# A change to a kernel

A Trainium2 kernel in raw Bass. Each change is traced through the code before it is run; then its result is given, and at the end why.

## The inputs

The reference program's inputs, by name, type and shape:

~~~text
x: float32 [64, 32, 256]
ctx_768: float32 [64, 257, 192]
L0_xattn_Wq: float32 [256, 256]
L0_xattn_bq: float32 [256]
L0_xattn_Wk: float32 [192, 256]
L0_xattn_bk: float32 [256]
L0_xattn_Wv: float32 [192, 256]
L0_xattn_bv: float32 [256]
L0_xattn_Wo: float32 [256, 256]
L0_xattn_bo: float32 [256]
L0_attn_Wq: float32 [256, 256]
L0_attn_bq: float32 [256]
L0_attn_Wk: float32 [256, 256]
L0_attn_bk: float32 [256]
L0_attn_Wv: float32 [256, 256]
L0_attn_bv: float32 [256]
L0_attn_Wo: float32 [256, 256]
L0_attn_bo: float32 [256]
L0_ffn_w_shared_in: float32 [256, 512]
L0_ffn_w_shared_out: float32 [256, 256]
L0_ffn_w1_shared: float32 [256, 512]
L0_ffn_w2: float32 [8, 256, 256]
L0_ffn_w_gate: float32 [256, 8]
L0_ffn_gate_bias: float32 [8]
~~~

## The kernel

This version passes the check below. Parts that the changes do not touch are left out, as marked.

~~~python
import concourse.bass as bass
from concourse import mybir
from contextlib import ExitStack
f32 = mybir.dt.float32
f32r = mybir.dt.float32r
ALU = mybir.AluOpType
ACT = mybir.ActivationFunctionType
AX = mybir.AxisListType
B, T, D = 64, 32, 256
S, C = 257, 192
H, HD = 16, 16
P = 128
TOK = B * T
NT = TOK // P
G = P // T
NG = B // G
HG = P // T
NHG = H // HG
DC = D // P
KT = 2
E, HID = 8, 256
# ... lines 22 to 27 left out
def perceiver_kernel(nc, x, ctx, xwq, xbq, xwk, xbk, xwv, xbv, xwo, xbo, awq, abq, awk, abk, awv, abv,
                     awo, abo, w_in, w_out, w1, w2, w_gate, gate_bias, out):
    stack = ExitStack()
    with stack:
        def sb(name, shape, dt=f32, on=stack):
            return on.enter_context(nc.sbuf_tensor(name, shape, dt))
        def sem(name, on=stack):
            return on.enter_context(nc.semaphore(name))
        pb = stack.enter_context(nc.psum_tensor("pb", [P, 8, 512], f32))
        ident = sb("ident", [P, P])
# ... lines 38 to 52 left out
        raw_in = sem("raw_in")
        ROWS = (slice(0, 64), slice(64, P))
        RAW_LOADS = 13
        def apart(eng):
            eng.nop(nofuse=True)
        cross = ExitStack()
        with cross:
            def sc(name, shape, dt=f32):
                return sb(name, shape, dt, cross)
# ... lines 62 to 70 left out
            CXl = [sc(f"CXl{k}", [P, 2, KT, P]) for k in range(2)]
            CXh = [sc(f"CXh{k}", [P, KT, 2, C - P]) for k in range(2)]
            ctx_in = [sem(f"ctx_in{k}", cross) for k in range(2)]
            ctx_v = ctx[:, 0:KT * P, :].rearrange("b (p t) c -> b p t c", t=KT)
            LOADS = 64
            def load_context(sp, n, k):
                for x in range(2):
                    src = ctx_v[n * 2 + x] if isinstance(n, int) else ctx_v[bass.ds(n * 2 + x, 1)].rearrange("a p t c -> p (a t) c")
                    sp.dma_start(CXl[k][:, x], src[:, :, 0:P]).then_inc(ctx_in[k], 16)
                    sp.dma_start(CXh[k][:, :, x], src[:, :, P:C]).then_inc(ctx_in[k], 16)
            pro = ExitStack()
            with pro:
# ... lines 83 to 103 left out
                x_in = [sem(f"x_in{b}", pro) for b in range(4)]
                wq_in, kv_in, bias_in, cl_in = (sem(n, pro) for n in ("wq_in", "kv_in", "bias_in", "cl_in"))
                consts, const_step = (sem(n, pro) for n in ("consts", "const_step"))
                stats, aggr, eps_added, rstd_ready, shift_step, xn_dve, xn_act, bq_scaled = (
                    sem(n, pro) for n in ("stats", "aggr", "eps_added", "rstd_ready", "shift_step", "xn_dve", "xn_act", "bq_scaled"))
                xt_done, xt_hi, xt_lo, q_done, q_hi, q_lo = (
                    sem(n, pro) for n in ("xt_done", "xt_hi", "xt_lo", "q_done", "q_hi", "q_lo"))
                wq_hi, wq_lo, kv_hi, kv_lo = (sem(n, pro) for n in ("wq_hi", "wq_lo", "kv_hi", "kv_lo"))
                cl_t, cl_hi, cl_lo, left_k, left_v, kl_hi, kl_lo = (
                    sem(n, pro) for n in ("cl_t", "cl_hi", "cl_lo", "left_k", "left_v", "kl_hi", "kl_lo"))
                x_v = x.rearrange("b t d -> (b t) d").rearrange("(n p) d -> p n d", p=P)
                with nc.Block() as block:
                    @block.sync
                    def _(sp):
                        sp.dma_start(X[:, 0:4, :], x_v[:, 0:4, :]).then_inc(x_in[0], 16)
                        sp.dma_start(wqraw[:], xwq.rearrange("(c p) n -> p c n", p=P)).then_inc(wq_in, 16)
                        for b in range(1, 4):
                            sp.dma_start(X[:, 4 * b:4 * b + 4, :], x_v[:, 4 * b:4 * b + 4, :]).then_inc(x_in[b], 16)
                        for k, w in enumerate((xwk, xwv)):
                            sp.dma_start(kvraw[:, k, 0, :], w[0:P, :]).then_inc(kv_in, 16)
                            sp.dma_start(kvraw[0:64, k, 1, :], w[P:C, :]).then_inc(kv_in, 16)
                            sp.dma_start(kvraw[64:P, k, 1, :], w[P:C, :]).then_inc(kv_in, 16)
                        sp.dma_start(ctxl[:], ctx[:, LAST, :]).then_inc(cl_in, 16)
# ... lines 127 to 129 left out
                    def _(pool):
# ... lines 131 to 153 left out
                        for b in range(4):
# ... lines 155 to 160 left out
                            nc.gpsimd.tensor_tensor(shift[:, t], mean_var[:, t, 0], rstd[:, t], ALU.mult).then_inc(shift_step, 1)
                            pool.wait_ge(shift_step, 2 * b + 1)
                            nc.gpsimd.tensor_scalar(shift[:, t], shift[:, t], -1.0, None, ALU.mult).then_inc(shift_step, 1)
                    @block.scalar
                    def _(act):
# ... lines 166 to 171 left out
                        def split_x(b):
                            for c in range(DC):
                                act.wait_ge(xt_done, 2 * b + c + 1)
                                nc.scalar.activation(xTh[:, c, 512 * b:512 * b + 512], pb[:, 2 * (b % 2) + c, :],
                                                     ACT.Copy).then_inc(xt_hi, 1)
# ... lines 177 to 182 left out
                        nc.scalar.activation(WQh[:], wqraw[:], ACT.Copy, scale=-SCALE).then_inc(wq_hi, 1)
# ... lines 184 to 194 left out
                        nc.scalar.activation(KVh[:], kvraw[:], ACT.Copy).then_inc(kv_hi, 1)
                        act.wait_ge(cl_t, 1)
                        nc.scalar.activation(CL[:, 0, :], pb[:, 6, 0:B], ACT.Copy)
                        nc.scalar.activation(CL[0:64, 2, :], pb[0:64, 6, B:2 * B], ACT.Copy).then_inc(cl_hi, 1)
# ... lines 199 to 209 left out
                    def _(dve):
# ... lines 211 to 225 left out
                        def split_x(b):
                            for c in range(DC):
                                dve.wait_ge(xt_hi, 2 * b + c + 1)
                                nc.vector.tensor_tensor(xTl[:, c, 512 * b:512 * b + 512], pb[:, 2 * (b % 2) + c, :],
                                                        xTh[:, c, 512 * b:512 * b + 512].bitcast(f32),
                                                        ALU.subtract).then_inc(xt_lo, 1)
                        def split_q(b):
                            for co in range(DC):
                                dve.wait_ge(q_hi, 2 * b + co + 1)
                                nc.vector.scalar_tensor_tensor(QTl[:, co, 512 * b:512 * b + 512], pb[:, 4 + co, :], bq4[:, co:co + 1],
                                                               QTh[:, co, 512 * b:512 * b + 512].bitcast(f32),
                                                               ALU.add, ALU.subtract).then_inc(q_lo, 1)
                        statistics(0)
                        dve.wait_ge(wq_hi, 1)
                        nc.vector.scalar_tensor_tensor(WQl[:], wqraw[:], -SCALE, WQh[:].bitcast(f32), ALU.mult, ALU.subtract).then_inc(wq_lo, 1)
# ... lines 241 to 246 left out
                        nc.vector.tensor_scalar(bq4[:], bq[:], -SCALE, None, ALU.mult).then_inc(bq_scaled, 1)
# ... lines 248 to 260 left out
                        nc.vector.tensor_tensor(CL[0:64, 3, :], pb[0:64, 6, B:2 * B], CL[0:64, 2, :].bitcast(f32),
                                                ALU.subtract).then_inc(cl_lo, 1)
# ... lines 263 to 275 left out
                    def _(pe):
# ... lines 277 to 306 left out
                        nc.tensor.transpose(pb[0:64, 6, B:2 * B], ctxl[:, P:C], ident[0:B, 0:B]).then_inc(cl_t, 1)
# ... lines 308 to 326 left out
            NP = B // 2
            TR = [sc(f"TR{k}", [P, 2, 3 * KT * P], f32r) for k in range(2)]
            KR = [sc(f"KR{k}", [P, DC, 2, 2, SP_], f32r) for k in range(2)]
            VR = [sc(f"VR{k}", [P, 2, KT, D]) for k in range(2)]
            QB = [sc(f"QB{k}", [P, 2, DC, HG, T], f32r) for k in range(2)]
            SC = [sc(f"SC{k}", [P, NHG, S]) for k in range(2)]
            PR = [sc(f"PR{k}", [P, NHG, S]) for k in range(2)]
            PTs = [sc(f"PTs{k}", [P, KT, NHG * P]) for k in range(2)]
            PL = sc("PL", [P, NHG, G])
            neg_max = [sc(f"neg_max{k}", [P, NHG]) for k in range(2)]
            sums = [sc(f"sums{k}", [P, NHG, 2]) for k in range(2)]
# ... lines 338 to 357 stand in the diff
            def over_pairs(eng, step):
                for j in range(2):
                    step(0, j, j)
                with eng.Fori(1, NG - 1) as i:
                    for j in range(2):
                        step(i, j, i * 2 + j)
                for j in range(2):
                    step(NG - 1, j, (NG - 1) * 2 + j)
            def before(p, n):
                return not isinstance(p, int) or p < n
            def after(p, n):
                return not isinstance(p, int) or p > n
            with nc.Block() as block:
                @block.sync
                def _(sp):
                    sp.dma_start(xwo_raw, xwo.rearrange("(c p) n -> p c n", p=P)).then_inc(wo_in, 16)
                    sp.dma_start(xbo_rows[:], xbo.rearrange("(a n) -> a n", a=1).broadcast_to([P, D])).then_inc(wo_in, 16)
                    for k, w in enumerate((awq, awk, awv, awo)):
                        sp.dma_start(aw_raw[:, k], w.rearrange("(o p) n -> p o n", p=P)).then_inc(raw_in, 16)
                    for k, w in enumerate((w_in, w1)):
                        sp.dma_start(wi_raw[:, :, k, :], w.rearrange("(c p) n -> p c n", p=P)).then_inc(raw_in, 16)
                    for row in (0, 32):
                        sp.dma_start(abo_raw[row:row + 1, :], abo.rearrange("(a n) -> a n", a=1)).then_inc(raw_in, 16)
                    with nc.allow_non_contiguous_dma(reason="biases, one element per partition"):
                        for k, b in enumerate((xbv, abq, abk, abv)):
                            sp.dma_start(bcol[:, k, :], b.rearrange("(c p) -> p c", p=P)).then_inc(raw_in, 16)
# ... lines 384 to 390 stand in the diff
                            src = w2_v[i:i + 1] if isinstance(i, int) else w2_v[bass.ds(i, 1)]
                            sp.dma_start(w2_raw(i), src.rearrange("a p n -> p a n")).then_inc(w2_in, 16)
                    over_pairs(sp, step)
                @block.gpsimd
                def _(pool):
                    for k in range(2):
                        last_i = nc.gpsimd.memset(KR[k][:, :, :, :, S:SP_].bitcast(f32), 0.0)
                    last_i.then_inc(pads, 1)
                    def queries(b, k):
                        reach(pool, s_done, (b - 1) * 2)
# ... lines 401 to 415 left out
                    def spread(i):
# ... lines 417 to 420 left out
                        nc.gpsimd.tensor_tensor(RST[:], sid, recip[:].rearrange("p g b -> p (g b)").unsqueeze(2).broadcast_to([P, NHG * G, T]),
                                                ALU.mult).then_inc(rst_ready, 1)
                        pool.wait_ge(pl_copied, i * 4 + 4)
                        nc.gpsimd.tensor_tensor(PST[:], sid, PL[:].rearrange("p g b -> p (g b)").unsqueeze(2).broadcast_to([P, NHG * G, T]),
                                                ALU.mult).then_inc(pst_ready, 1)
                    queries(0, 0)
                    last_keys(0, 0)
                    def step(i, j, p):
# ... lines 429 to 440 left out
                        if j == 1:
                            pool.wait_ge(w2_in, i * 16 + 16)
                            apart(pool)
                            raw = w2_raw(i)
                            nc.gpsimd.tensor_copy(W2h[:, bass.ds(i, 1), :], raw).then_inc(w2_hi, 1)
                            pool.wait_ge(w2_hi, i + 1)
                            apart(pool)
                            nc.gpsimd.tensor_tensor(W2l[:, bass.ds(i, 1), :], raw, W2h[:, bass.ds(i, 1), :].bitcast(f32), ALU.subtract)
                            pool.wait_ge(wo_in, 32)
                            xt = X[:, bass.ds(i, 1), :]
                            nc.gpsimd.tensor_tensor(xt, xt, xbo_rows[:].unsqueeze(1), ALU.add)
                            if isinstance(i, int) and i == 0:
                                nc.gpsimd.tensor_copy(XWOh[:], xwo_raw).then_inc(wo_hi, 1)
                                pool.wait_ge(wo_hi, 1)
                                nc.gpsimd.tensor_tensor(XWOl[:], xwo_raw, XWOh[:].bitcast(f32), ALU.subtract)
                    over_pairs(pool, step)
                    last_probabilities(B - 1, 1, 3)
# ... lines 458 to 466 stand in the diff
                        for c in range(DC):
                            nc.scalar.activation(KR[k][:, c, 0, :, 0:LAST], psK[c].rearrange("p (x n) -> p x n", x=2), ACT.Identity,
                                                 bias=bk[:, c:c + 1]).then_inc(k_hi, 1)
                    def values(n, k):
                        act.wait_ge(v_done, n + 1)
                        reach(act, pv_done, (n - 1) * 2)
                        for x in range(2):
                            last = nc.scalar.activation(VR[k][:, x].rearrange("p t n -> p (t n)"), psP[x], ACT.Copy)
                        last.then_inc(v_evac, 1)
                    def exponentials(b, k, n, par, gs):
                        for g in gs:
                            act.wait_ge(clipped, b * 4 + g + 1)
                            if g == 0:
                                reach(act, pt_done, b - 1)
                                reach(act, pl_copied, b - 1)
                            if g == 0 and k == 0:
                                reach(act, recip_done, n - 1)
                            nc.scalar.activation(PR[k][:, g, :], SC[k][:, g, :], ACT.Exp, bias=neg_max[k][:, g:g + 1], scale=-1.0,
                                                 accum_out=sums[par][:, g, k:k + 1]).then_inc(exp_done, 1)
                    def weights(b, k, kts):
                        reach(act, pv_done, b - 1)
# ... lines 488 to 496 stand in the diff
                        if after(p, 0):
                            exponentials(a - 1, 1, p - 1, 1 - j, (2, 3))
# ... lines 499 to 522 stand in the diff
                                                       KR[k][:, c, 0, :, 0:LAST].bitcast(f32), ALU.add, ALU.subtract).then_inc(k_lo, 1)
                    def clip(b, k, c):
                        dve.wait_ge(s_done, b * 2 + c + 1)
                        reach(dve, exp_done, (b - 1) * 4)
                        for r in range(2):
                            g = 2 * c + r
                            nc.vector.tensor_scalar(SC[k][:, g, :], psS[r][:, 0:S], -CLAMP, CLAMP, ALU.max, ALU.min,
                                                    accum_out=neg_max[k][:, g:g + 1]).then_inc(clipped, 1)
                    def weights(b, k):
                        reach(dve, pv_done, b - 1)
                        dve.wait_ge(pt_done, b + 1)
                        nc.vector.tensor_copy(PTs[k][:, 1, :], psP[1]).then_inc(pt_dve, 1)
                    def reciprocals(n, k, i):
                        dve.wait_ge(exp_done, n * 8 + 8)
                        if k == 0:
                            reach(dve, rst_ready, i)
                        nc.vector.reciprocal(recip[:, :, 2 * k:2 * k + 2], sums[k][:]).then_inc(recip_done, 1)
                    def finish_first(i):
                        o = psO.rearrange("p (cb e q) -> p cb e q", e=2, q=T)
                        dve.wait_ge(rt_done, i + 1)
                        vl = VLT[:, :, bass.ds(i * G, G)].unsqueeze(3).broadcast_to([P, DC, G, T])
                        nc.vector.tensor_tensor(parts[0][:].rearrange("p (c b) q -> p c b q", c=DC),
                                                psM[:, 0:DC * P].rearrange("p (c b q) -> p c b q", c=DC, b=G), vl, ALU.mult).then_inc(fin_step, 1)
                        dve.wait_ge(fin_step, i * 3 + 1)
                        nc.vector.scalar_tensor_tensor(parts[1][:], o[:, :, 0, :], pair_mask[:, 0:1], parts[0][:],
                                                       ALU.mult, ALU.add).then_inc(fin_step, 1)
                    def finish_odd(i):
                        o = psO.rearrange("p (cb e q) -> p cb e q", e=2, q=T)
                        dve.wait_ge(fin_step, i * 3 + 2)
                        nc.vector.scalar_tensor_tensor(parts[0][:], o[:, :, 1, :], pair_mask[:, 1:2], parts[1][:],
# ... lines 553 to 565 stand in the diff
                        if j == 1 and after(i, 0):
                            finish_odd(i - 1)
                        if after(p, 0):
                            weights(a - 2, 0)
                        clip(a, 0, 1)
                        if after(p, 0):
# ... lines 572 to 586 stand in the diff
                    weights(B - 2, 0)
                    reciprocals(NP - 1, 1, NG)
                    weights(B - 1, 1)
                    finish_first(NG - 1)
                    finish_odd(NG - 1)
# ... lines 592 to 617 stand in the diff
                            for h in ((0, 1), (1, 0))[phase]:
                                c = h ^ phase
                                last = nc.tensor.matmul(psK[c], KV[w][ROWS[h], 0, 0, c * P:c * P + P], TR[k][ROWS[h], t, LOW],
                                                        start=(phase, m) == (0, 0), stop=False, skip_group_check=True)
                        for m, (w, t) in enumerate(PASSES):
                            for h in ((0, 1), (1, 0))[phase]:
                                c = h ^ phase
                                last = nc.tensor.matmul(psK[c][:, h * KT * P:h * KT * P + KT * P], KV[w][ROWS[h], 0, 1, c * P:c * P + P],
                                                        TR[k][ROWS[h], t, HIGH:HIGH + KT * P], start=False, stop=(phase, m) == (1, 2),
                                                        skip_group_check=True)
                        last.then_inc(k_done if phase else k_crossed, 1)
                    def value_low(k, kt, swapped):
                        for m, (w, t) in enumerate(PASSES):
                            for h in range(2):
                                x = h ^ swapped
                                o = (x * KT + kt) * P
                                last = nc.tensor.matmul(psP[x][:, D * kt:D * kt + D], TR[k][ROWS[h], t, o:o + P], KV[w][ROWS[h], 1, 0, :],
                                                        start=(swapped, kt, m) == (1, 0, 0), stop=(swapped, kt, m) == (0, KT - 1, 2),
                                                        skip_group_check=True)
                        return last
                    def value_high(k, kt):
                        for m, (w, t) in enumerate(PASSES):
                            for x in range(2):
                                o = HIGH + kt * P
                                nc.tensor.matmul(psP[x][:, D * kt:D * kt + D], TR[k][ROWS[x], t, o:o + P], KV[w][ROWS[x], 1, 1, :],
# ... lines 643 to 649 stand in the diff
                            value_low(k, 1, 1).then_inc(v_crossed, 1)
                        else:
                            pe.wait_ge(v_crossed, n + 1)
                            for kt in range(KT):
                                value_high(k, kt)
                            value_low(k, 0, 0)
                            value_low(k, 1, 0).then_inc(v_done, 1)
                    def scores(b, x, n, k, c):
                        pe.wait_ge(k_lo, n * 2 + c + 1)
# ... lines 659 to 667 left out
                    def transpose_weights(b, k, phase):
                        if phase == 0:
                            pe.wait_ge(exp_done, b * 4 + 4)
                        else:
                            pe.wait_ge(pt_crossed, b + 1)
# ... lines 673 to 678 left out
                        last.then_inc(pt_done if phase else pt_crossed, 1)
                    def weigh(k, par, j):
                        for kt in range(KT):
                            for c in range(DC):
                                o = (c * G + j) * 64
                                for jj in range(4):
                                    r = slice(32 * jj, 32 * jj + 32)
                                    last = nc.tensor.matmul(psO[r, o:o + 64], VR[par][:, k, kt, c * P + 32 * jj:c * P + 32 * jj + 32],
                                                            PTs[k][:, kt, (c * 4 + jj) * 64:(c * 4 + jj) * 64 + 64],
# ... lines 688 to 697 stand in the diff
                                rhs = rst[:].rearrange("p (c e b) q -> p e c (b q)", c=DC, e=2)[:, par]
# ... lines 699 to 716 stand in the diff
                            pe.wait_ge(v_evac, p + 1)
                            transpose_weights(a - 2, 0, 0)
                        scores(a, 0, p, j, 1)
                        if after(p, 0):
                            transpose_weights(a - 2, 0, 1)
                        if more:
                            keys(p + 1, 1 - j, 1)
                        if after(p, 0):
                            pe.wait_ge(pt_act, p * 2 - 1)
                            pe.wait_ge(pt_dve, p * 2 - 1)
                            transpose_weights(a - 1, 1, 0)
                            if j == 1:
                                reach(pe, fin_step, i * 3)
                            weigh(0, 1 - j, 0 if j else 2)
# ... lines 731 to 748 stand in the diff
                    pe.wait_ge(v_evac, NP)
                    transpose_weights(B - 2, 0, 0)
                    transpose_weights(B - 2, 0, 1)
                    pe.wait_ge(pt_act, NP * 2 - 1)
                    pe.wait_ge(pt_dve, NP * 2 - 1)
                    transpose_weights(B - 1, 1, 0)
                    weigh(0, 1, 2)
                    transpose_weights(B - 1, 1, 1)
# ... lines 757 to 763 stand in the diff
        WGh, WGl = sb("WGh", [P, DC, E], f32r), sb("WGl", [P, DC, E], f32r)
        bias_rows = sb("bias_rows", [P, D], f32r)
        ones_row = sb("ones_row", [P, P], f32r)
        decay = sb("decay", [P, T])
        KTm = sb("KTm", [P, DC, TOK])
        V = OT[:].rearrange("p t c n -> p t (c n)")
        def split_mm(o, pairs, start=True, stop=True):
            n = len(pairs)
            for a, (lhs, rhs) in enumerate(pairs):
# ... lines 773 to 777 left out
        cols, cols_i = sb("cols", [P, E]), sb("cols_i", [P, E], mybir.dt.int32)
# ... lines 779 to 793 left out
        F = {n: sem("f_" + n) for n in names}
# ... lines 795 to 831 left out
        def exponentials(act, t):
            wait(act, "shift_ready", t + 1)
            wait(act, "prob_ready", t)
            nc.scalar.activation(expo[:], shifted[:], ACT.Exp).then_inc(F["exp_done"], 1)
# ... lines 836 to 840 left out
        def probabilities(pool, t):
            wait(pool, "prec_ready", t + 1)
            wait(pool, "probT_ready", t)
            nc.gpsimd.tensor_tensor(prob[:], expo[:], prec[:].unsqueeze(2).broadcast_to([P, H, T]),
                                    ALU.mult).then_inc(F["prob_ready"], 1)
# ... lines 846 to 852 left out
        with blk:
# ... lines 854 to 861 left out
            (o_hi, o_lo, y_done, x1_ready, st_ready, mv_ready, ve_ready, rs_ready, xn_done, tr_done, tr_hi, tr_lo,
             p_done, p_evac, bq4_ready, cols_step) = (sem("a_" + n, blk) for n in (
# ... lines 864 to 869 left out
            (ws_in, wg_in, dist_step, awt_done, wi_hi, wi_lo, aw_hi, aw_lo, s_g_hi, rows_zero) = (sem("w_" + n, blk) for n in (
                 "ws_in", "wg_in", "dist_step", "awt_done", "wi_hi", "wi_lo", "aw_hi", "aw_lo", "s_g_hi", "rows_zero"))
            with nc.Block() as block:
                @block.sync
                def _(sp):
                    sp.dma_start(ws_raw[:], w_out.rearrange("(c p) n -> p c n", p=P)).then_inc(ws_in, 16)
                    sp.dma_start(wg_raw[:], w_gate.rearrange("(c p) n -> p c n", p=P)).then_inc(wg_in, 16)
# ... lines 877 to 882 left out
                def _(act):
# ... lines 884 to 907 left out
                    for k in range(4):
                        act.wait_ge(awt_done, k + 1)
                        nc.scalar.activation(AWh[:, k], pb[:, 4 + k, :].rearrange("p (c n) -> p c n", c=DC), ACT.Copy).then_inc(aw_hi, 1)
                    for c in range(DC):
                        nc.scalar.activation(WIh[:, c], wi_raw[:, c], ACT.Copy).then_inc(wi_hi, 1)
                    def step(k, first, last):
                        if not last and not first:
                            split_o(k + 1)
                        if first:
                            act.wait_ge(ws_in, 16)
                            nc.scalar.activation(WSh[:], ws_raw[:], ACT.Copy).then_inc(s_g_hi, 1)
                            act.wait_ge(wg_in, 16)
                            nc.scalar.activation(WGh[:], wg_raw[:], ACT.Copy).then_inc(s_g_hi, 1)
                            act.wait_ge(rows_zero, 1)
                            nc.scalar.activation(bias_rows[0:1], abo_raw[0:1], ACT.Copy)
                            nc.scalar.activation(abo_hi[32:33], abo_raw[32:33], ACT.Copy).then_inc(s_g_hi, 1)
# ... lines 924 to 928 left out
                        for c in range(DC):
# ... lines 930 to 932 left out
                            nc.scalar.activation(bh[:, c, :], pb[:, 4 + c, :], ACT.Copy).then_inc(tr_hi, 1)
# ... lines 934 to 938 left out
                def _(dve):
                    dve.wait_ge(raw_in, 16 * RAW_LOADS)
                    nc.vector.tensor_scalar(bq4[:], bcol[:, 1, :], SCALE, None, ALU.mult).then_inc(bq4_ready, 1)
                    def split_o(k):
                        for c in range(DC):
                            dve.wait_ge(o_hi, k * 2 + c + 1)
                            nc.vector.scalar_tensor_tensor(ol[:, c, :].rearrange("p (t n) -> p t n", n=P), OT[:, bass.ds(k * 4, 4), c, :],
                                                           bcol[:, 0, c:c + 1], oh[:, c, :].bitcast(f32).rearrange("p (t n) -> p t n", n=P),
                                                           ALU.add, ALU.subtract).then_inc(o_lo, 1)
                    def split_in(k):
                        dve.wait_ge(aw_hi, k + 1)
                        nc.vector.tensor_tensor(AWl[:, k], pb[:, 4 + k, :].rearrange("p (c n) -> p c n", c=DC),
                                                AWh[:, k].bitcast(f32), ALU.subtract).then_inc(aw_lo, 1)
                    split_o(0)
                    def step(k, first, last):
# ... lines 954 to 970 left out
                        for t in range(4):
                            nc.vector.tensor_scalar(xnb[:, t, :].unsqueeze(1), X[:, bass.ds(k * 4 + t, 1), :], mv[:, t, 0:1],
                                                    rs[:, t:t + 1], ALU.subtract, ALU.mult).then_inc(xn_done, 1)
                        if not last:
                            split_o(k + 1)
                        for c in range(DC):
                            dve.wait_ge(tr_hi, k * 2 + c + 1)
                            nc.vector.tensor_tensor(bl[:, c, :], pb[:, 4 + c, :], bh[:, c, :].bitcast(f32),
                                                    ALU.subtract).then_inc(tr_lo, 1)
                        if first:
# ... lines 981 to 983 left out
                            nc.vector.tensor_tensor(WIl[:, 1], wi_raw[:, 1], WIh[:, 1].bitcast(f32), ALU.subtract).then_inc(wi_lo, 1)
# ... lines 985 to 1003 left out
                def _(pool):
                    def step(k, first, last):
# ... lines 1006 to 1016 left out
                        if first:
                            pool.wait_ge(wi_hi, 1)
                            pool.wait_ge(o_lo, 4)
                            nc.gpsimd.tensor_tensor(WIl[:, 0], wi_raw[:, 0], WIh[:, 0].bitcast(f32), ALU.subtract).then_inc(wi_lo, 1)
                    nc.gpsimd.memset(ones_row[:].bitcast(f32), 1.0)
                    nc.gpsimd.memset(bias_rows[:].bitcast(f32), 0.0).then_inc(rows_zero, 1)
                    nc.gpsimd.iota(ii[:], pattern=[[T, G], [1, T]], base=0, channel_multiplier=-1).then_inc(dist_step, 1)
# ... lines 1024 to 1026 left out
                    nc.gpsimd.affine_select(out=dist[1][:], in_=dist[0][:], compare_op=ALU.is_ge, fill=MASKED, base=0,
                                            pattern=[[-T, G], [-1, T]], channel_multiplier=1).then_inc(dist_step, 1)
                    pool.wait_ge(dist_step, 3)
                    nc.gpsimd.affine_select(out=dist[2][:], in_=dist[1][:], compare_op=ALU.is_ge, fill=0.0, base=0,
                                            pattern=[[-T, G], [0, T]], channel_multiplier=1).then_inc(dist_step, 1)
                    pool.wait_ge(dist_step, 4)
                    nc.gpsimd.affine_select(out=dist[3][:], in_=dist[2][:], compare_op=ALU.is_ge, fill=0.0, base=T - 1,
                                            pattern=[[T, G], [0, T]], channel_multiplier=-1).then_inc(dist_step, 1)
# ... lines 1035 to 1095 left out
        with fin:
# ... lines 1097 to 1131 left out
            with nc.Block() as block:
                @block.sync
                def _(sp):
                    out_v = out.rearrange("b t d -> (b t) d").rearrange("(n p) d -> n p d", p=P)
                    with sp.Fori(0, NT) as t:
                        sp.wait_ge(F["tile_done"], t + 1)
                        sp.dma_start(out_v[bass.ds(t, 1)].rearrange("a p n -> p a n"), X[:, bass.ds(t, 1), :]).then_inc(F["stored"], 16)
                    sp.wait_ge(F["stored"], 16 * NT)
                @block.gpsimd
                def _(pool):
# ... lines 1142 to 1155 left out
                    def step(s, par):
# ... lines 1157 to 1163 left out
                        if prepares(s) and not starts(s):
                            wait(pool, "s_done", u)
                            for c in range(DC):
                                block_keys(s + 2, par, c).then_inc(F["kb_ready"], 1)
# ... lines 1168 to 1179 left out
                def _(act):
# ... lines 1181 to 1191 left out
                    def step(s, par):
                        u = s + 1
                        if hides(s):
                            wait(act, "kt_done", s + 1)
                            wait(act, "l_done", s * 2)
                            nc.scalar.activation(gh[:], psG[:, 0:D].rearrange("p (c t) -> p c t", c=DC), ACT.Copy).then_inc(F["g_hi"], 1)
# ... lines 1198 to 1215 left out
                        if hides(s):
# ... lines 1217 to 1219 left out
                            nc.scalar.activation(HTh[par][:], psG.rearrange("p (a c t) -> p a c t", a=2, c=DC), ACT.Copy).then_inc(F["ht_hi"], 1)
# ... lines 1221 to 1226 left out
                def _(dve):
                    def accumulate(t, par, m, halves=(0, 1)):
                        xt = X[:, bass.ds(t, 1), :]
                        wait(dve, "ex_done", t * 5 + m + 1)
                        bank = 6 + (m + par) % 2
                        if m == 0:
                            wait(dve, "x2_ready", t + 1)
                            nc.vector.tensor_tensor(xt, pb[:, bank, 0:D].unsqueeze(1), xt, ALU.add).then_inc(F["acc_chain"], 1)
                            return
                        wait(dve, "gw_ready", t + 1)
                        for h in halves:
                            e = 2 * (m - 1) + h
                            wait(dve, "acc_chain", t * ACC + m + h)
                            nc.vector.scalar_tensor_tensor(xt, pb[:, bank, D * h:D * h + D].unsqueeze(1), gw[par][:, e:e + 1], xt,
                                                           ALU.mult, ALU.add).then_inc(F["acc_chain"], 1)
                    def silu_half(s, a):
                        wait(dve, "th_done", s * 2 + a + 1)
                        nc.vector.scalar_tensor_tensor(half[:, a, :], th[:, a, :], 1.0, pb[:, 4 + a, 0:HID], ALU.add, ALU.mult).then_inc(F["half_ready"], 1)
                    def hidden(s, a):
# ... lines 1246 to 1248 left out
                        nc.vector.scalar_tensor_tensor(hid[:, a, :], half[:, a, :], 0.5, pb[:, 4 + a, HID:2 * HID],
                                                       ALU.mult, ALU.mult).then_inc(F["hid_ready"], 1)
                    def step(s, par):
                        u, po = s + 1, 1 - par
                        if hides(s):
                            wait(dve, "g_hi", s + 1)
                            nc.vector.tensor_tensor(gl[:], psG[:, 0:D].rearrange("p (c t) -> p c t", c=DC), gh[:].bitcast(f32),
                                                    ALU.subtract).then_inc(F["g_lo"], 1)
# ... lines 1257 to 1270 left out
                        if hides(s):
# ... lines 1272 to 1276 left out
                            nc.vector.tensor_scalar(gprob[:], gexp[:], grec[:], None, ALU.mult).then_inc(F["gprob_ready"], 1)
# ... lines 1278 to 1341 left out
                def _(pe):
                    def experts(t, par, units):
                        wait(pe, "ht_lo", t + 1)
                        for m in units:
# ... lines 1346 to 1348 left out
                            bank = 6 + (m + par) % 2
# ... lines 1350 to 1429 left out
~~~

## The check

Each version is built for the chip and then run in the instruction-level simulator with its race detector on. The run must end, and the outputs must be finite and agree with the reference within bounds. A version can fail by a data race, a semaphore race, a deadlock, NaN or inf, wrong values, a read of memory that it has not written, or a refusal by the build. The simulator fills memory that was never written with NaN and refuses most reads of bytes that still belong to an earlier tile.

## Change 1, to the kernel above

~~~diff
--- before.py
+++ after.py
@@ -338,20 +338,22 @@
             recip = sc("recip", [P, NHG, G])
             RST, PST = sc("RST", [P, NHG * G, T]), sc("PST", [P, NHG * G, T])
             parts = [sc(f"part{k}", [P, DC * G, T]) for k in range(2)]
+            recip_rows = sc("recip_rows", [P, DC * P])
             xwo_raw = OT[:, NT - DC:NT].rearrange("p t c n -> p t (c n)")
             def w2_raw(i):
                 return OT[:, bass.ds(i, 1)].rearrange("p t c n -> p t (c n)")
             names = ("t_done", "t_hi", "t_lo", "k_done", "k_hi", "k_lo", "q_ready", "key_ready", "v_done", "v_evac",
                      "s_done", "clipped", "m_free", "exp_done", "pl_copied", "pt_done", "pt_act",
                      "pt_dve", "pv_done", "recip_done", "rst_ready", "pst_ready", "rt_done", "fin_step",
-                     "w2_in", "w2_hi", "wo_in", "wo_hi", "pads", "k_crossed", "v_crossed", "pt_crossed", "t_crossed")
+                     "w2_in", "w2_hi", "wo_in", "wo_hi", "pads", "k_crossed", "v_crossed", "pt_crossed", "m_copied")
             (t_done, t_hi, t_lo, k_done, k_hi, k_lo, q_ready, key_ready, v_done, v_evac, s_done, clipped,
              m_free, exp_done, pl_copied, pt_done, pt_act, pt_dve, pv_done, recip_done, rst_ready, pst_ready,
-             rt_done, fin_step, w2_in, w2_hi, wo_in, wo_hi, pads, k_crossed, v_crossed, pt_crossed, t_crossed) = (sem(n, cross) for n in names)
-            psK, psP, psS, psO, psM = (pb[:, 0, :], pb[:, 1, :]), (pb[:, 2, :], pb[:, 3, :]), (pb[:, 4, :], pb[:, 5, :]), pb[:, 6, :], pb[:, 7, :]
-            psT = pb[:, 0:2, 0:3 * P]
+             rt_done, fin_step, w2_in, w2_hi, wo_in, wo_hi, pads, k_crossed, v_crossed, pt_crossed, m_copied) = (sem(n, cross) for n in names)
+            psK, psP, psS, psO, psM = (pb[:, 0, :], pb[:, 1, :]), (pb[:, 2, :], pb[:, 3, :]), (pb[:, 4, :], pb[:, 5, :]), pb[:, 6, :], pb[:, 0, :]
+            psT = pb[:, 7, :]
             w2_v = w2.rearrange("e (c p) n -> (e c) p n", p=P)
             LOW, HIGH = slice(0, 2 * KT * P), 2 * KT * P
+            CHANNELS = ((LOW, psT), (slice(HIGH, HIGH + KT * P), psT[:, 0:KT * P]))
             def reach(eng, s, value):
                 if not isinstance(value, int) or value > 0:
                     eng.wait_ge(s, value)
@@ -384,7 +386,7 @@
                     sp.dma_start(gate_b[:], gate_bias.rearrange("(a n) -> a n", a=1).broadcast_to([P, E])).then_inc(raw_in, 16)
                     def step(i, j, p):
                         if before(p, NP - 2):
-                            sp.wait_ge(t_done, p + 1)
+                            sp.wait_ge(t_done, p * 2 + 2)
                             load_context(sp, p + 2, j)
                         if j == 0:
                             reach(sp, w2_hi, i)
@@ -458,9 +460,14 @@
                     spread(NG - 1)
                 @block.scalar
                 def _(act):
-                    def context_hi(n, k):
-                        act.wait_ge(t_done, n + 1)
-                        nc.scalar.activation(TR[k][:, 0, :].rearrange("p (a n) -> p a n", a=2), psT, ACT.Copy).then_inc(t_hi, 1)
+                    def context_hi(n, k, part):
+                        cols, ps = CHANNELS[part]
+                        act.wait_ge(t_done, n * 2 + part + 1)
+                        nc.scalar.activation(TR[k][:, 0, cols], ps, ACT.Copy).then_inc(t_hi, 1)
+                    def reciprocal_rows(i):
+                        act.wait_ge(rt_done, i + 1)
+                        reach(act, m_free, i)
+                        nc.scalar.activation(recip_rows[:], psM[:, DC * P:2 * DC * P], ACT.Copy).then_inc(m_copied, 1)
                     def keys_hi(n, k):
                         act.wait_ge(k_done, n + 1)
                         reach(act, s_done, (n - 1) * 4)
@@ -488,9 +495,11 @@
                         act.wait_ge(pt_done, b + 1)
                         for kt in kts:
                             nc.scalar.activation(PTs[k][:, kt, :], psP[kt], ACT.Copy).then_inc(pt_act, 1)
-                    context_hi(0, 0)
+                    context_hi(0, 0, 0)
+                    context_hi(0, 0, 1)
+                    context_hi(1, 1, 0)
                     keys_hi(0, 0)
-                    context_hi(1, 1)
+                    context_hi(1, 1, 1)
                     def step(i, j, p):
                         a = p * 2
                         values(p, j)
@@ -499,24 +508,28 @@
                             weights(a - 2, 0, (0,))
                         if before(p, NP - 1):
                             keys_hi(p + 1, 1 - j)
-                        exponentials(a, 0, p, j, (0,))
                         if after(p, 0):
                             weights(a - 1, 1, (0,))
-                        exponentials(a, 0, p, j, (1,))
+                        exponentials(a, 0, p, j, (0,))
                         if before(p, NP - 2):
-                            context_hi(p + 2, j)
-                        exponentials(a, 0, p, j, (2, 3))
+                            context_hi(p + 2, j, 0)
+                        exponentials(a, 0, p, j, (1, 2, 3))
+                        if before(p, NP - 2):
+                            context_hi(p + 2, j, 1)
                         exponentials(a + 1, 1, p, j, (0, 1))
+                        if j == 0 and after(i, 0):
+                            reciprocal_rows(i - 1)
                     over_pairs(act, step)
                     exponentials(B - 1, 1, NP - 1, 1, (2, 3))
                     weights(B - 2, 0, (0,))
                     weights(B - 1, 1, (0,))
+                    reciprocal_rows(NG - 1)
                 @block.vector
                 def _(dve):
-                    def context_lo(n, k):
-                        dve.wait_ge(t_hi, n + 1)
-                        nc.vector.tensor_tensor(TR[k][:, 1, :].rearrange("p (a n) -> p a n", a=2), psT,
-                                                TR[k][:, 0, :].bitcast(f32).rearrange("p (a n) -> p a n", a=2), ALU.subtract).then_inc(t_lo, 1)
+                    def context_lo(n, k, part):
+                        cols, ps = CHANNELS[part]
+                        dve.wait_ge(t_hi, n * 2 + part + 1)
+                        nc.vector.tensor_tensor(TR[k][:, 1, cols], ps, TR[k][:, 0, cols].bitcast(f32), ALU.subtract).then_inc(t_lo, 1)
                     def keys_lo(n, k, c):
                         dve.wait_ge(k_hi, n * 2 + c + 1)
                         nc.vector.scalar_tensor_tensor(KR[k][:, c, 1, :, 0:LAST], psK[c].rearrange("p (x n) -> p x n", x=2), bk[:, c:c + 1],
@@ -553,13 +566,16 @@
                                                        ALU.mult, ALU.add).then_inc(fin_step, 1)
                     def finish_scale(i):
                         dve.wait_ge(fin_step, i * 3 + 3)
+                        dve.wait_ge(m_copied, i + 1)
                         nc.vector.tensor_tensor(OT[:, bass.ds(i, 1), :, :].rearrange("p a c t -> p (a c t)"),
-                                                parts[0][:].rearrange("p cb q -> p (cb q)"), psM[:, DC * P:2 * DC * P],
+                                                parts[0][:].rearrange("p cb q -> p (cb q)"), recip_rows[:],
                                                 ALU.mult).then_inc(m_free, 1)
-                    context_lo(0, 0)
+                    context_lo(0, 0, 0)
+                    context_lo(0, 0, 1)
+                    context_lo(1, 1, 0)
                     for c in range(DC):
                         keys_lo(0, 0, c)
-                    context_lo(1, 1)
+                    context_lo(1, 1, 1)
                     def step(i, j, p):
                         a = p * 2
                         clip(a, 0, 0)
@@ -572,15 +588,18 @@
                             reciprocals(p - 1, 1 - j, i)
                         if before(p, NP - 1):
                             keys_lo(p + 1, 1 - j, 0)
-                            keys_lo(p + 1, 1 - j, 1)
                         if after(p, 0):
                             weights(a - 1, 1)
                         clip(a + 1, 1, 0)
+                        if before(p, NP - 2):
+                            context_lo(p + 2, j, 0)
+                        if before(p, NP - 1):
+                            keys_lo(p + 1, 1 - j, 1)
                         if j == 1 and after(i, 0):
                             finish_scale(i - 1)
+                        clip(a + 1, 1, 1)
                         if before(p, NP - 2):
-                            context_lo(p + 2, j)
-                        clip(a + 1, 1, 1)
+                            context_lo(p + 2, j, 1)
                         if j == 0 and after(i, 0):
                             finish_first(i - 1)
                     over_pairs(dve, step)
@@ -592,26 +611,24 @@
                     finish_scale(NG - 1)
                 @block.tensor
                 def _(pe):
-                    def transpose_context(n, k, loads, phase):
-                        if phase == 0:
-                            pe.wait_ge(ctx_in[k], loads)
-                            reach(pe, k_lo, n * 2)
-                        else:
-                            pe.wait_ge(t_crossed, n + 1)
-                        apart(pe)
-                        tiles = [CXl[k][:, x, t, :] for x in range(2) for t in range(KT)]
-                        tiles += [CXh[k][:, t].rearrange("p x c -> p (x c)") for t in range(KT)]
-                        for m in range(3):
-                            for h in range(2):
-                                bank = h ^ phase
-                                o = psT[:, bank, m * P + 64 * h:m * P + 64 * h + 64]
-                                last = nc.tensor.transpose(o, tiles[3 * bank + m][ROWS[h]], ident[ROWS[h], ROWS[h]])
-                        last.then_inc(t_done if phase else t_crossed, 1)
+                    def transpose_low(n, k, loads):
+                        pe.wait_ge(ctx_in[k], loads)
+                        reach(pe, t_lo, n * 2)
+                        for x in range(2):
+                            for t in range(KT):
+                                o = (x * KT + t) * P
+                                last = nc.tensor.transpose(psT[:, o:o + P], CXl[k][:, x, t, :], ident[:])
+                        last.then_inc(t_done, 1)
+                    def transpose_high(n, k):
+                        pe.wait_ge(t_lo, n * 2 + 1)
+                        for t in range(KT):
+                            last = nc.tensor.transpose(psT[:, t * P:t * P + P], CXh[k][:, t].rearrange("p x c -> p (x c)"), ident[:])
+                        last.then_inc(t_done, 1)
                     PASSES = ((0, 0), (0, 1), (1, 0))
                     KV = (KVh, KVl)
                     def keys(n, k, phase):
                         if phase == 0:
-                            pe.wait_ge(t_lo, n + 1)
+                            pe.wait_ge(t_lo, n * 2 + 2)
                         else:
                             pe.wait_ge(k_crossed, n + 1)
                         for m, (w, t) in enumerate(PASSES):
@@ -643,7 +660,7 @@
                                                  start=False, stop=False, skip_group_check=True)
                     def values(n, k, phase):
                         if phase == 0:
-                            pe.wait_ge(t_lo, n + 1)
+                            pe.wait_ge(t_lo, n * 2 + 2)
                             reach(pe, pt_act, (n - 1) * 2)
                             reach(pe, pt_dve, (n - 1) * 2)
                             value_low(k, 0, 1)
@@ -688,10 +705,10 @@
                                                             start=(j, kt, c) == (0, 0, 0),
                                                             stop=(j, kt, c) == (G - 1, KT - 1, DC - 1), skip_group_check=True)
                         last.then_inc(pv_done, 1)
-                    def finish(i):
+                    def finish(i, keys_out):
                         pe.wait_ge(rst_ready, i + 1)
                         pe.wait_ge(pst_ready, i + 1)
-                        reach(pe, m_free, i)
+                        pe.wait_ge(k_lo, keys_out)
                         for m, rst in enumerate((PST, RST)):
                             for par in range(2):
                                 o = psM[ROWS[par], m * DC * P:(m + 1) * DC * P].rearrange("p (c n) -> p c n", c=DC)
@@ -699,18 +716,21 @@
                                 last = nc.tensor.matmul(o, head_rows[:, par, ROWS[par]], rhs, start=True, stop=True, skip_group_check=True)
                         last.then_inc(rt_done, 1)
                     pe.wait_ge(pads, 1)
-                    transpose_context(0, 0, LOADS, 0)
-                    transpose_context(0, 0, LOADS, 1)
+                    transpose_low(0, 0, LOADS)
+                    transpose_high(0, 0)
                     keys(0, 0, 0)
                     keys(0, 0, 1)
+                    transpose_low(1, 1, LOADS)
                     values(0, 0, 0)
                     values(0, 0, 1)
-                    transpose_context(1, 1, LOADS, 0)
-                    transpose_context(1, 1, LOADS, 1)
+                    transpose_high(1, 1)
                     def step(i, j, p):
                         a = p * 2
                         more = before(p, NP - 1)
                         scores(a, 0, p, j, 0)
+                        if j == 1 and after(i, 0):
+                            pe.wait_ge(fin_step, i * 3 - 2)
+                            pe.wait_ge(m_copied, i)
                         if more:
                             keys(p + 1, 1 - j, 0)
                         if after(p, 0):
@@ -731,18 +751,20 @@
                             transpose_weights(a - 1, 1, 1)
                         scores(a + 1, 1, p, j, 0)
                         if before(p, NP - 2):
-                            transpose_context(p + 2, j, i * LOADS + 2 * LOADS, 0)
+                            transpose_low(p + 2, j, i * LOADS + 2 * LOADS)
                         if after(p, 0):
                             pe.wait_ge(pt_act, p * 2)
                             pe.wait_ge(pt_dve, p * 2)
                             weigh(1, 1 - j, 1 if j else 3)
-                        if before(p, NP - 2):
-                            transpose_context(p + 2, j, i * LOADS + 2 * LOADS, 1)
+                        if isinstance(p, int) and p == 0:
+                            pe.wait_ge(v_evac, 1)
                         if more:
                             values(p + 1, 1 - j, 0)
                         scores(a + 1, 1, p, j, 1)
                         if j == 0 and after(i, 0):
-                            finish(i - 1)
+                            finish(i - 1, p * 2 + 4)
+                        if before(p, NP - 2):
+                            transpose_high(p + 2, j)
                         if more:
                             values(p + 1, 1 - j, 1)
                     over_pairs(pe, step)
@@ -757,7 +779,7 @@
                     pe.wait_ge(pt_act, NP * 2)
                     pe.wait_ge(pt_dve, NP * 2)
                     weigh(1, 1, 3)
-                    finish(NG - 1)
+                    finish(NG - 1, NP * 2)
         AWh, AWl = sb("AWh", [P, 4, DC, D], f32r), sb("AWl", [P, 4, DC, D], f32r)
         WIh, WIl = sb("WIh", [P, DC, 2, 2 * HID], f32r), sb("WIl", [P, DC, 2, 2 * HID], f32r)
         WSh, WSl = sb("WSh", [P, DC, D], f32r), sb("WSl", [P, DC, D], f32r)
~~~

### Trace

1. Hunks in order.
 - Declarations: new `recip_rows` [128, 256] f32. `t_crossed` is replaced by `m_copied`. `psM` moves from bank 7 to bank 0, which is also `psK[0]`. `psT` moves from banks 0 and 1 to bank 7. `CHANNELS` splits the context into LOW (512 columns) and HIGH (256).
 - SP: the reload waits for `t_done` at `p * 2 + 2`.
 - ACT: `context_hi` comes in two parts, `reciprocal_rows` is new, and the step is reordered.
 - DVE: `context_lo` comes in two parts, `finish_scale` reads `recip_rows`, and `keys_lo(..., 1)` moves later.
 - PE: `transpose_low` and `transpose_high` replace the row-tiled transposes. `keys` and `values` wait for `t_lo` at `n * 2 + 2`. `finish` waits on `k_lo`. Waits on `fin_step`, `m_copied` and `v_evac` are added.

2. Shapes and space. Each low transpose is [128, 128] against the full `ident`, into columns 0:128 up to 384:512 of bank 7, exactly 2 KiB. The high ones use 0:256. The old tile order (four low tiles, then two high) matches LOW 0:512 and HIGH 512:768. `HIGH` is assigned on the line before `CHANNELS`. ACT and DVE may read PSUM and write SBUF. `recip_rows` adds 1 KiB per partition; the total cannot be formed from the printed lines. One semaphore name replaces another.

3. Is bank 7 reused too early? `transpose_low(n)` waits `reach(pe, t_lo, n * 2)`, and `transpose_high(n)` waits `n * 2 + 1`. DVE increments `t_lo` after `t_hi`, so both readers have finished. The counts are low(0)=1, high(0)=2, low(1)=3, high(1)=4, and low(2)=5 in step 0. PE issues them in that order, and `context_hi` waits `n * 2 + part + 1`. The numbers agree.

4. `TR` and the context buffers. `context_hi(p+2)` overwrites `TR[j]`, last read by `keys(p)` and `values(p)`. Those are ahead of `transpose_low(p+2)` on PE, and the Trainium skill states that matmuls complete in program order, so `t_done` covers them. SP waits for `2p+2`, which is `transpose_high(p)`, before reloading `CXl` and `CXh`. The value `i * LOADS + 2 * LOADS` is 128 for p=0, the second load of that buffer.

5. The old transpose carried `reach(pe, k_lo, n * 2)`, now gone. Can `keys(p+1)` overwrite bank 1 before `keys_lo(p, ..., 1)` has read it? `keys(p+1)` waits `t_lo` at `2p+4`, the increment of `context_lo(p+1, ..., 1)`. In step p-1, DVE issues `keys_lo(p, ..., 1)`, then `clip(a + 1, 1, 1)`, then that `context_lo`. The prologue likewise puts `context_lo(1, 1, 1)` after both `keys_lo(0, 0, c)`. VectorE is strict FIFO, so the later increment closes the question.

6. Bank 0 written by `finish`. At p=2, `finish(0, 8)` waits `k_lo` 8, so `keys_lo(3, ...)` is done for both c. At p=3, before `keys(4, ...)`, PE waits `fin_step` 1 and `m_copied` 1, covering the DVE and ACT reads of `psM`. At p=62 the wait is `k_lo` 128. At p=63 PE waits `fin_step` 91 and `m_copied` 31, even without keys, so the tail `finish(31, 64)` finds bank 0 free. Dropping `reach(pe, m_free, i)` is covered by these waits.

7. `recip_rows`. ACT's `reciprocal_rows(i)` waits `reach(act, m_free, i)`, so `finish_scale(i - 1)` has read the old copy. `finish_scale(i)` waits `m_copied` at `i + 1` before reading. First read follows first write.

8. `psP` at the first trip. `values(1, ..., 0)` writes banks 2 and 3, which hold the values of pair 0 until ACT evacuates them. The added `pe.wait_ge(v_evac, 1)` covers this. Later trips have `pt_act` and `pt_dve` at `p * 2`.

9. Deadlock, middle trip p=2i.
 - ACT blocks at `context_hi(p + 2, j, 1)` until PE passes `finish` and `transpose_high`.
 - `finish` needs `k_lo` 2p+4. DVE reaches it after `context_lo(p + 2, j, 0)`, which needs only `transpose_low(p+2)` and ACT's earlier `context_hi(p + 2, j, 0)`.
 - `scores(a + 1, 1, p, j, 1)` comes after `clip(a + 1, 1, 0)`, ahead of that on DVE.
 - `rst_ready` and `pst_ready` come from `spread(i - 1)`, whose latest inputs, the sums and the last probabilities of pair p-1, are complete early in the step.
 - `clip(a + 1, ...)` asks for `exp_done` 4a, exponentials through batch a-1.
 
 No cycle appears in the printed lines; the Pool step's body is left out.

10. Tail. ACT ends with `reciprocal_rows(NG - 1)`, waiting `rt_done` 32 and `m_free` 31; the latter comes from `finish_scale(30)` in step 63. DVE's `finish_scale(NG - 1)` waits `m_copied` 32. This terminates.

11. Who reads bank 0 after `finish`? Before the change only DVE read `psM`, through `finish_first` and `finish_scale`. Now ACT runs `act.wait_ge(rt_done, i + 1)` and reads `psM[:, DC * P:2 * DC * P]`, columns 256:512. DVE runs `dve.wait_ge(rt_done, i + 1)` and reads `psM[:, 0:DC * P]`, columns 0:256. Both are the same 2 KiB bank over all 128 partitions. Does anything order the two reads?

12. At p=2, ACT arrives after `exponentials(a + 1, 1, p, j, (0, 1))`, which needs only `clip(a + 1, 1, 0)`. DVE arrives after `clip(a + 1, 1, 1)` and `context_lo(p + 2, j, 1)`. The latter waits for ACT's `context_hi`, but that is before ACT's read, not after it. `m_copied` is waited for by `finish_scale` and PE, never by `finish_first`. ACT's other wait is `m_free` from the previous group. Neither read waits for the other, and one increment of `rt_done` releases both. In the tail both again wait for `rt_done` 32 with no link.

13. Do disjoint columns or read-only access excuse this? The Trainium skill's PSUM page says no: ScalarE and VectorE on one bank and quadrant collide, reads against reads included, whether the bytes are the same or disjoint columns, and the readers mostly get wrong data. Other printed shared reads are ordered, for example: `keys_lo` waits `k_hi`, `context_lo` waits `t_hi`, `split_x` waits `xt_hi`. Bytes alone would not conflict, since neither access writes, so the outcome depends on the detector judging by bank.

14. Weighing. Storage reuse, counts and waits close, and no value error or deadlock follows from the printed lines. The one unclosed place is the ACT and DVE pair on bank 0 after `rt_done`, present in every group from the first. The forecast is a PSUM bank conflict between `reciprocal_rows` and `finish_first`; a detector that ignores pairs of reads would let the version pass.

Verdict before the run: it fails with a data race (chance of passing: 39 in 100).

### Result

The version failed with a data race.

~~~text
PsumBankConflict: PSUM bank conflict (core 0): DVE READ(pb) and the earlier Activation READ(pb) both use PSUM bank 0, partitions 0-31, and nothing orders them: the earlier instruction is Activation instruction #82 and engine DVE is only synchronized with Activation instructions through #79.
Prior Instruction I-985 : ACT Activation wait:S[m_free]>=R[Activation_tmp_982] out=[dt.float32@recip_rows_set:[[256, 128], [1, 256]]] in=[dt.float32@pb_set+256:[[4096, 128], [1, 256]], 0, 1, 0] func=ActivationFunctionType.Copy  update:S[m_copied]++1
Current Instruction I-1303 : DVE TensorTensor out=[dt.float32@part0_set:[[256, 128], [1, 256]]] in=[dt.float32@pb_set:[[4096, 128], [1, 256]], dt.float32@VLT_set:R[DVE_tmp_1310][[128, 128], [64, 2], [1, 4], [0, 32]]] op=AluOpType.mult  update:S[fin_step]++1
~~~

## Trying a fix

Step 12 found this. Activation #82 is `reciprocal_rows`, and the DVE TensorTensor is `finish_first`; both read bank 0, while DVE knows Activation only through #79. `finish_first` must wait for `m_copied`, at its single definition, which serves loop and tail alike.

~~~diff
--- before.py
+++ after.py
@@ -554,4 +554,5 @@
                         o = psO.rearrange("p (cb e q) -> p cb e q", e=2, q=T)
                         dve.wait_ge(rt_done, i + 1)
+                        dve.wait_ge(m_copied, i + 1)
                         vl = VLT[:, :, bass.ds(i * G, G)].unsqueeze(3).broadcast_to([P, DC, G, T])
                         nc.vector.tensor_tensor(parts[0][:].rearrange("p (c b) q -> p c b q", c=DC),
~~~

`m_copied` reaches i + 1 only when ACT has finished its read, so the bank 0 reads become ordered. ACT's copy needs `m_free` i, given by `finish_scale(i - 1)`, which DVE issues earlier, and its preceding exponentials need only earlier clips; no cycle follows, tail included. The next `m_copied` increment waits for `finish_scale(i)`, after this wait. A second conflict hidden behind the first, or one in left-out lines, is the remaining risk. Chance of passing: 87 in 100.

The patched version passed the check.

The pass confirms that making `finish_first` wait for `m_copied` orders the two readers; the patched version was not run on a chip. It cures the fault and gives up the overlap of ACT's copy with DVE's first multiply. The older `m_copied` waits in `finish_scale` and on PE are now redundant but harmless. "need only earlier clips" is false: `exponentials` also waits for `pt_done`, `pl_copied` and `recip_done`.

## Why change 1 failed

The rule, on the Trainium skill's PSUM page, is that two engines may not use one bank and quadrant at the same time, reads and disjoint columns included. Before the change both halves also shared one bank, but the printed code read them on DVE alone, so the rule on two engines did not apply between these reads. On a chip, overlapping reads raise `PSUM_COLLISION` and mostly return wrong data.

The trace in hindsight. The forecast was right. Steps 11 to 13 decided it, and the run settles step 13's doubt whether the detector judges reads by bank.

False counts, none touching the cause: `NP = B // 2` is 32 and `NG` is 16, so the last pair is 31.
- Step 6, "At p=62 the wait is `k_lo` 128": it is p=30 and 64. "At p=63 PE waits `fin_step` 91 and `m_copied` 31": it is p=31, 43 and 15. "`finish(31, 64)`" is `finish(15, 64)`.
- Step 10, "`rt_done` 32 and `m_free` 31" and "`finish_scale(30)` in step 63": 16, 15, and `finish_scale(14)` in step 31. "`finish_scale(NG - 1)` waits `m_copied` 32": 16.
- Step 12, "`rt_done` 32": 16.

Step 12's "needs only `clip(a + 1, 1, 0)`" leaves out the `pt_done` and `pl_copied` waits in `exponentials`; the message shows that they did not order the pair.

Step 9 rests partly on left-out Pool and `scores` lines; the patched version's run ended, so no deadlock showed there.

To carry over. When a change hands one part of a PSUM bank to a second engine, check whether the old reader and the new one can hold the same bank and quadrant at once, even for reads of disjoint columns. A shared producer semaphore orders each reader after the write, not the readers against each other.
